# Degree-normalised graph convolution with residual connection and layer normalisation

A Trainium2 kernel in raw Bass, and a series of changes to it. Each change is traced through the code, then its result is given.

The kernel walks 16 steps over 512-wide blocks of the adjacency matrix. In each step the tensor engine multiplies 16 chunks, some from `cache`, some from the four-slot `stream` ring, into four PSUM banks, and the vector engine folds them into `out_acc`, in the last step into `stage`. Row degrees come from vector sums of kept and streamed chunks and scalar-engine sums of `natural` blocks; the gpsimd engine raises them to the power -0.5. From step `FIRST_SPLIT` to step 14, chosen chunks are split into `hi` and `lo` parts by the scalar and vector engines, over memory that earlier buffers have released. The last step transposes, adds the residual and normalises; counted semaphores order everything, and `vector_order` fixes the vector engine's sequence before the last step from a timing model.

## The reference

~~~python
import numpy as np
import jax
import jax.numpy as jnp
def _softmax(x, axis=-1):
    return jax.nn.softmax(x, axis=axis)
def _gelu(x):
    return jax.nn.gelu(x, approximate=True)
def _silu(x):
    return jax.nn.silu(x)
def _sigmoid(x):
    return jax.nn.sigmoid(x)
def _layernorm(x, axis=-1, eps=1e-05):
    m = jnp.mean(x, axis=axis, keepdims=True)
    v = jnp.var(x, axis=axis, keepdims=True)
    return (x - m) / jnp.sqrt(v + eps)
def _scatter_add(tgt, idx, src, axis=0):
    return tgt.at[idx].add(src)
def _segment_sum(src, seg, n):
    return jax.ops.segment_sum(src, seg, n)
kernel_name = 'mk_adj_resnorm_d1_adj_r2_46f6d3'
def setup_inputs(seed: int=0):
    np.random.seed(seed)
    _w = jnp.asarray
    def _rec_inputs():
        import jax
        import jax.numpy as jnp
        _gk = jax.random.key(seed)
        x = -0.000929 + 1 * jax.random.normal(jax.random.fold_in(_gk, 1), (8192, 128), jnp.float32)
        _a = jax.random.bernoulli(jax.random.fold_in(_gk, 2), 0.000488281, (8192, 8192))
        _a = jnp.logical_or(_a, jnp.swapaxes(_a, -1, -2))
        _a = jnp.logical_or(_a, jnp.eye(8192, dtype=bool))
        _af = _a.astype(jnp.float32)
        _af = _af * jax.random.uniform(jax.random.fold_in(_gk, 3), (8192, 8192), jnp.float32, 0.05, 1)
        adj = _af
        return (x, adj)
    x, adj = _rec_inputs()
    def _L0_gnn_setup():
        import jax, jax.numpy as jnp
        import numpy as np
        N, IN_F, OUT_F = (4096, 128, 128)
        key = jax.random.key(seed)
        k1, k2, k3 = jax.random.split(key, 3)
        x = jax.random.normal(k1, (N, IN_F), dtype=jnp.float32)
        adj = jax.random.uniform(k2, (N, N), dtype=jnp.float32)
        limit = np.sqrt(6.0 / (IN_F + OUT_F)).astype(np.float32)
        weight = jax.random.uniform(k3, (IN_F, OUT_F), dtype=jnp.float32, minval=-limit, maxval=limit)
        return {'x': x, 'adj': adj, 'weight': weight}
    _L0_gnn_all = _L0_gnn_setup()
    _L0_gnn_in = {k: v for k, v in _L0_gnn_all.items() if k in ('weight',)}
    del _L0_gnn_all
    return {'x': x, 'adj': adj, 'L0_gnn_weight': _L0_gnn_in['weight']}
def reference(x, adj, L0_gnn_weight):
    import jax
    import jax.numpy as jnp
    def _L0_gnn_ref(x, adj, weight):
        import jax, jax.numpy as jnp
        import numpy as np
        N, IN_F, OUT_F = (4096, 128, 128)
        degree = jnp.sum(adj, axis=1)
        d_is = degree ** (-0.5)
        normalized_adj = d_is[:, None] * adj * d_is[None, :]
        support = x @ weight
        out = normalized_adj @ support
        return out
    x = _layernorm(x + _L0_gnn_ref(x, adj, L0_gnn_weight), axis=-1)
    return x
_drawn_inputs = setup_inputs
def setup_inputs(seed=0):
    import zlib
    import numpy as np
    out = dict(_drawn_inputs(seed))
    spreads = {}
    factors = {}
    for name, (base, spread) in spreads.items():
        noise = np.random.default_rng([zlib.crc32(name.encode()), seed]).standard_normal(out[name].shape)
        drawn = base * np.exp(spread * noise) if base else spread * noise
        out[name] = jnp.asarray(drawn.astype(out[name].dtype))
    for name, factor in factors.items():
        out[name] = (out[name] * factor).astype(out[name].dtype)
    return out
~~~

## The kernel

This version passes the check below.

~~~python
from contextlib import ExitStack
import concourse.bass as bass
from concourse import mybir
F32 = mybir.dt.float32
F32R = mybir.dt.float32r
ALU = mybir.AluOpType
ACT = mybir.ActivationFunctionType
AX_X = mybir.AxisListType.X
P = 128
N = 8192
F = 128
B = 4
C = B * P
S = N // C
NEAR = 3
RING = 4
BANKS = 4
FAR_RING = 6
EPS = 1e-5
LOAD_TIME = 0.85
LOAD_LATENCY = 0.55
SUM_TIME = 0.7
SPLIT_TIME = 0.75
SPLIT_SOONER = 1.5
FOLD_LATER = 0.6
KEPT_FIRST, KEPT_STEP = 1, 3
XR = 8
X_ROW = S - 1 - 2 * NEAR
OLD = 12
TAIL = 2
FIRST_SPLIT = 11
SPLIT_AT = {k: (2, 4, 6, 7, 8, 9, 10, 11, 12, 13) for k in range(FIRST_SPLIT, S - 1)}
SPLIT_RING = 2
SPLITS = len(SPLIT_AT[FIRST_SPLIT])
CACHE_AT = [d * (d + 1) // 2 for d in range(NEAR + 1)]
CACHE_SLOTS = CACHE_AT[NEAR] + NEAR + 1
def cached_count(k):
    return 1 + min(NEAR, k)
def stream_count(k):
    return S - cached_count(k)
def stream_before(k):
    return sum(stream_count(t) for t in range(k))
def far_count(r):
    return max(0, S - 1 - NEAR - r)
def kept_count(r):
    return min(NEAR, S - 1 - r) + 1
def is_split(k, pos):
    return k in SPLIT_AT and pos in SPLIT_AT[k]
def split_index(k, pos):
    return B * (SPLITS * (k - FIRST_SPLIT) + SPLIT_AT[k].index(pos))
def split_before(k, pos):
    at = split_index(k, pos) // B - SPLIT_RING
    if at < 0:
        return None
    k = FIRST_SPLIT + at // SPLITS
    return k, SPLIT_AT[k][at % SPLITS]
def split_slot(k, pos):
    return split_index(k, pos) // B % SPLIT_RING
def load_order(k):
    kept = [("kept", d) for d in range(kept_count(k + 1))] if k + 1 < S else []
    far = [("far", n) for n in range(far_count(k + 1))] if k + 1 < S else []
    if k < 0:
        out = []
        while kept or far:
            out += kept[:1] + far[:3]
            kept, far = kept[1:], far[3:]
        return out
    streams = [("stream", m) for m in range(stream_count(k))]
    head = cached_count(k) + 1
    extras = far[:head] + kept + far[head:]
    out, room, extras = streams[:RING] + extras[:head], streams[RING:-TAIL], extras[head:]
    for i, s in enumerate(room):
        out += extras[len(extras) * i // len(room):len(extras) * (i + 1) // len(room)]
        out.append(s)
    return out + streams[-TAIL:]
def vector_order():
    order = []
    loads_end = 0.0
    end = {}
    freed = []
    last_end = 0.0
    scaled_at = 0.0
    def product(k, pos, begin):
        nonlocal last_end
        last_end = max(last_end, begin, scaled_at) + (SPLIT_TIME if is_split(k, pos) else 1)
        end[k, pos] = last_end
        order.append((last_end + FOLD_LATER, "fold", k, pos))
        if is_split(k, pos):
            order.append((last_end - SPLIT_TIME - SPLIT_SOONER, "split", k, pos))
    for k in range(S):
        row_there = last_end
        kept_there = []
        for pos in range(cached_count(k)):
            product(k, pos, last_end)
        for kind, m in load_order(k):
            begin = loads_end
            if kind == "stream" and len(freed) >= RING:
                begin = max(begin, freed[-RING])
            if kind == "kept" and (k, m) in end and k >= m:
                begin = max(begin, end[k, m])
            loads_end = begin + LOAD_TIME
            there = loads_end + LOAD_LATENCY
            if kind == "kept":
                kept_there.append(there)
            if kind == "stream":
                if k + 1 + m < S:
                    order.append((there, "stream", k, m))
                product(k, cached_count(k) + m, there)
                freed.append(last_end)
            else:
                row_there = there
        for d, there in enumerate(kept_there):
            at = max(there, end[k, KEPT_FIRST + KEPT_STEP * d])
            order.append((at, "kept", k + 1, d))
            row_there = max(row_there, at)
        if k + 1 < S:
            at = max(row_there + SUM_TIME, end[k, S - TAIL - 1]) + 0.2
            order.append((at, "degree", k + 1, 0))
            scaled_at = at + 1
    return [work for _, *work in sorted(order, key=lambda work: work[0])]
def gnn_layernorm(nc, adj_t, adj_n, x_t, x_n, weight, out):
    with ExitStack() as ctx:
        def sb(name, shape):
            return ctx.enter_context(nc.sbuf_tensor(name, shape, F32))
        def psum(name, shape):
            return ctx.enter_context(nc.psum_tensor(name, shape, F32))
        def sem(name):
            return ctx.enter_context(nc.semaphore(name))
        stream = sb("stream", [P, RING, B, C])
        cache = sb("cache", [P, CACHE_SLOTS * B * C])
        out_acc = sb("out_acc", [P, N])
        pair_sum = sb("pair_sum", [P, 2, C])
        quad_sum = sb("quad_sum", [P, 2, C])
        row_parts = sb("row_parts", [P, C])
        scaled = sb("scaled", [P, 2, B, F])
        xt = sb("xt", [P, C])
        w_sb = sb("w_sb", [P, F])
        ident = sb("ident", [P, P])
        ones = sb("ones", [P, 1])
        minus_half = sb("minus_half", [P, B])
        far_parts = sb("far_parts", [P, B, S])
        far_sum = sb("far_sum", [P, B])
        degree = sb("degree", [P, B])
        d_is = sb("d_is", [P, S, B])
        stats = sb("stats", [P, 2, B, 6])
        mean_var = sb("mean_var", [P, 2, B, 2])
        var_eps = sb("var_eps", [P, 2, B])
        rstd = sb("rstd", [P, 2, B])
        shift = sb("shift", [P, 2, B])
        row_acc_new = sb("row_acc_new", [P, S - OLD, C])
        with nc.sbuf_tensor("natural", [P, FAR_RING, C], F32) as natural:
            with nc.sbuf_tensor("row_acc_old", [P, OLD, C], F32) as row_acc_old:
                pass
        hi = ctx.enter_context(nc.sbuf_tensor("hi", [P, SPLIT_RING, B, C], F32R))
        lo = ctx.enter_context(nc.sbuf_tensor("lo", [P, SPLIT_RING, B, C], F32R))
        s_hi = ctx.enter_context(nc.sbuf_tensor("s_hi", [P, B, F], F32R))
        s_lo = ctx.enter_context(nc.sbuf_tensor("s_lo", [P, B, F], F32R))
        def row_acc(r):
            return row_acc_old[:, r, :] if r < OLD else row_acc_new[:, r - OLD, :]
        stage = row_acc_new[:, 0:2, :]
        y = row_acc_new[:, 2:4, :].rearrange("p a (b f) -> p a b f", b=B)
        result_at = (CACHE_AT[NEAR] + (X_ROW + 2) % (NEAR + 1)) * B * C
        result = cache[:, result_at:result_at + 2 * B * F]\
            .rearrange("p (a b f) -> p a b f", a=2, b=B)
        x_at = (CACHE_AT[NEAR] + X_ROW % (NEAR + 1)) * B * C
        x_res = cache[:, x_at:x_at + XR * B * F].rearrange("p (a b f) -> p a b f", a=XR, b=B)
        prod = psum("prod", [P, BANKS, C])
        support = psum("support", [P, B, F])
        deg_ps = psum("deg_ps", [P, C])
        turned = psum("turned", [P, 2, B, F])
        stream_loaded = [sem(f"stream_loaded{i}") for i in range(RING)]
        kept_loaded = [sem(f"kept_loaded{i}") for i in range(NEAR + 1)]
        natural_loaded = [sem(f"natural_loaded{i}") for i in range(FAR_RING)]
        weight_loaded = sem("weight_loaded")
        xt_loaded = sem("xt_loaded")
        xres_loaded = [sem(f"xres_loaded{i}") for i in range(XR)]
        consts_ready = sem("consts_ready")
        ident_zero = sem("ident_zero")
        chunk_multiplied = sem("chunk_multiplied")
        chunk_folded = sem("chunk_folded")
        pair_done = sem("pair_done")
        quad_done = sem("quad_done")
        row_added = sem("row_added")
        natural_summed = sem("natural_summed")
        far_reduced = sem("far_reduced")
        row_parts_ready = sem("row_parts_ready")
        hi_ready = sem("hi_ready")
        lo_ready = sem("lo_ready")
        split_multiplied = sem("split_multiplied")
        s_hi_ready = sem("s_hi_ready")
        s_lo_ready = sem("s_lo_ready")
        support_ready = sem("support_ready")
        degree_parts_ready = sem("degree_parts_ready")
        degree_ready = sem("degree_ready")
        d_is_ready = sem("d_is_ready")
        scaled_ready = sem("scaled_ready")
        turned_ready = sem("turned_ready")
        y_ready = sem("y_ready")
        stats_ready = sem("stats_ready")
        mean_ready = sem("mean_ready")
        var_ready = sem("var_ready")
        rstd_ready = sem("rstd_ready")
        shift_ready = sem("shift_ready")
        result_ready = sem("result_ready")
        stored = [sem(f"stored{i}") for i in range(2)]
        def chunk_of(k, pos):
            n = cached_count(k)
            return k - pos if pos < n else (k + 1 + pos - n) % S
        def chunk_in(k, pos):
            if pos < cached_count(k):
                r = k - pos
                at = (CACHE_AT[pos] + r % (pos + 1)) * B * C
                return (cache[:, at:at + B * C].rearrange("p (b c) -> p b c", b=B),
                        kept_loaded[pos], 16 * (r + 1))
            q = stream_before(k) + pos - cached_count(k)
            return stream[:, q % RING, :, :], stream_loaded[q % RING], 16 * (q // RING + 1)
        def wait_split_used(engine, k, pos, b):
            before = split_before(k, pos)
            if before is None:
                return
            if b == B - 1:
                engine.wait_ge(chunk_multiplied, S * before[0] + before[1] + 1)
            else:
                engine.wait_ge(split_multiplied, split_index(*before) // B * (B - 1) + b + 1)
        order = vector_order()
        sums = [("kept", 0, d) for d in range(kept_count(0))]
        sums += [tuple(work) for work in order if work[0] in ("kept", "stream")]
        summed = {work: n for n, work in enumerate(sums)}
        block = ctx.enter_context(nc.Block())
        @block.sync
        def _(sp):
            sp.dma_start(w_sb[:, :], weight).then_inc(weight_loaded, 16)
            def load_xt(r):
                if r > 0:
                    sp.wait_ge(support_ready, r)
                sp.dma_start(xt[:, :], x_t[r]).then_inc(xt_loaded, 16)
            def load_x_res(p):
                if p >= XR:
                    sp.wait_ge(y_ready, B * (p - XR + 1))
                sp.dma_start(x_res[:, p % XR, :, :], x_n[chunk_of(S - 1, p)])\
                    .then_inc(xres_loaded[p % XR], 16)
            far_seen = 0
            load_xt(0)
            for k in range(-1, S):
                if k >= 0 and k + 1 < S:
                    load_xt(k + 1)
                if k == S - 2:
                    sp.wait_ge(chunk_multiplied, S * (X_ROW + 1 + NEAR) + NEAR + 1)
                    for p in range(XR):
                        load_x_res(p)
                for kind, m in load_order(k):
                    if kind == "stream":
                        q = stream_before(k) + m
                        if q >= RING:
                            kk, mm = k, m - RING
                            while mm < 0:
                                kk -= 1
                                mm += stream_count(kk)
                            sp.wait_ge(chunk_multiplied, S * kk + cached_count(kk) + mm + 1)
                            if ("stream", kk, mm) in summed:
                                sp.wait_ge(pair_done, summed["stream", kk, mm] + 1)
                        sp.dma_start(stream[:, q % RING, :, :], adj_t[k, (k + 1 + m) % S])\
                            .then_inc(stream_loaded[q % RING], 16)
                        if k == S - 1 and m >= 3 and XR + m - 3 < S:
                            load_x_res(XR + m - 3)
                    if kind == "kept":
                        r, d = k + 1, m
                        if r - d - 1 >= 0:
                            sp.wait_ge(chunk_multiplied, S * k + d + 1)
                        if r > 0:
                            sp.wait_ge(kept_loaded[d], 16 * r)
                        at = (CACHE_AT[d] + r % (d + 1)) * B * C
                        sp.dma_start(cache[:, at:at + B * C],
                                     adj_t[r + d, r].rearrange("p b c -> p (b c)"))\
                            .then_inc(kept_loaded[d], 16)
                    if kind == "far":
                        r, n = k + 1, m
                        for b in range(B):
                            z = B * far_seen + b
                            if z >= FAR_RING:
                                sp.wait_ge(natural_summed, z - FAR_RING + 1)
                            sp.dma_start(natural[:, z % FAR_RING, :],
                                         adj_n[r, r + NEAR + 1 + n, b])\
                                .then_inc(natural_loaded[z % FAR_RING], 16)
                        far_seen += 1
        @block.gpsimd
        def _(pool):
            nc.gpsimd.memset(ident[:, :], 0.0).then_inc(ident_zero, 1)
            nc.gpsimd.memset(ones[:, :], 1.0).then_inc(consts_ready, 1)
            nc.gpsimd.memset(minus_half[:, :], -0.5).then_inc(consts_ready, 1)
            pool.wait_ge(ident_zero, 1)
            nc.gpsimd.affine_select(out=ident[:, :], in_=ident[:, :], compare_op=ALU.not_equal,
                                    fill=1.0, base=0, pattern=[[-1, P]], channel_multiplier=1)\
                .then_inc(consts_ready, 1)
            pool.wait_ge(consts_ready, 3)
            for r in range(S):
                pool.wait_ge(degree_ready, r + 1)
                nc.gpsimd.tensor_tensor(d_is[:, r, :], degree[:, :], minus_half[:, :], ALU.pow)\
                    .then_inc(d_is_ready, 1)
            for p in range(S):
                pool.wait_ge(var_ready, p + 1)
                if p >= 2:
                    pool.wait_ge(result_ready, B * (p - 1))
                nc.gpsimd.tensor_tensor(rstd[:, p % 2, :], var_eps[:, p % 2, :], minus_half[:, :],
                                        ALU.pow).then_inc(rstd_ready, 1)
        @block.scalar
        def _(act):
            far_seen = [0]
            def sum_far_chunk(r, n):
                if n == 0 and r > 0:
                    act.wait_ge(far_reduced, r)
                for b in range(B):
                    z = B * far_seen[0] + b
                    act.wait_ge(natural_loaded[z % FAR_RING], 16 * (z // FAR_RING + 1))
                    block_in = natural[:, z % FAR_RING, :]
                    nc.scalar.activation(block_in, block_in, ACT.Copy,
                                         accum_out=far_parts[:, b, n:n + 1])\
                        .then_inc(natural_summed, 1)
                far_seen[0] += 1
            def scale_support(r):
                act.wait_ge(support_ready, r + 1)
                act.wait_ge(d_is_ready, r + 1)
                if r >= 2:
                    act.wait_ge(chunk_multiplied, S * (r - 1))
                for b in range(B):
                    nc.scalar.activation(scaled[:, r % 2, b, :], support[:, b, :], ACT.Copy,
                                         scale=d_is[:, r, b:b + 1]).then_inc(scaled_ready, 1)
                if r not in SPLIT_AT:
                    return
                if r > FIRST_SPLIT:
                    act.wait_ge(chunk_multiplied, S * (r - 1) + SPLIT_AT[r - 1][-1] + 1)
                else:
                    act.wait_ge(row_parts_ready, OLD)
                    act.wait_ge(natural_summed, B * sum(far_count(t) for t in range(S)))
                act.wait_ge(scaled_ready, B * (r + 1))
                nc.scalar.activation(s_hi[:, :, :], scaled[:, r % 2, :, :], ACT.Copy)\
                    .then_inc(s_hi_ready, 1)
            def split_high(k, pos):
                if not is_split(k, pos):
                    return
                chunk, loaded, count = chunk_in(k, pos)
                act.wait_ge(loaded, count)
                for b in range(B):
                    z = split_index(k, pos) + b
                    wait_split_used(act, k, pos, b)
                    nc.scalar.activation(hi[:, split_slot(k, pos), b, :], chunk[:, b, :],
                                         ACT.Copy)\
                        .then_inc(hi_ready, 1)
            def normalise(p):
                act.wait_ge(shift_ready, p + 1)
                if p >= 2:
                    act.wait_ge(stored[p % 2], 16 * (p // 2))
                for b in range(B):
                    nc.scalar.activation(result[:, p % 2, b, :], y[:, p % 2, b, :], ACT.Identity,
                                         scale=rstd[:, p % 2, b:b + 1],
                                         bias=shift[:, p % 2, b:b + 1]).then_inc(result_ready, 1)
                act.wait_ge(result_ready, B * (p + 1))
                act.dma_start(out[chunk_of(S - 1, p)], result[:, p % 2, :, :])\
                    .then_inc(stored[p % 2], 16)
            for k in range(-1, S - 1):
                if k >= 0:
                    for pos in range(cached_count(k)):
                        split_high(k, pos)
                for kind, m in load_order(k):
                    if kind == "far":
                        sum_far_chunk(k + 1, m)
                    if kind == "stream":
                        pos = cached_count(k) + m
                        if pos == S - TAIL:
                            scale_support(k + 1)
                        split_high(k, pos)
                if k < 0:
                    scale_support(0)
            for p in range(S):
                normalise(p)
            for i in range(2):
                act.wait_ge(stored[i], 16 * (S // 2))
        @block.tensor
        def _(pe):
            def prepare(r, first=False):
                pe.wait_ge(xt_loaded, 16 * (r + 1))
                if first:
                    pe.wait_ge(weight_loaded, 16)
                    pe.wait_ge(consts_ready, 3)
                else:
                    pe.wait_ge(scaled_ready, B * r)
                for b in range(B):
                    ins = nc.tensor.matmul(support[:, b, :], xt[:, b * P:(b + 1) * P], w_sb[:, :],
                                           start=True, stop=True)
                ins.then_inc(support_ready, 1)
                pe.wait_ge(row_parts_ready, r + 1)
                if not first:
                    pe.wait_ge(degree_ready, r)
                for b in range(B):
                    ins = nc.tensor.matmul(deg_ps[:, b:b + 1], row_parts[:, b * P:(b + 1) * P],
                                           ones[:, :], start=True, stop=True)
                ins.then_inc(degree_parts_ready, 1)
            def multiply(bank, s_k, chunk):
                for b in range(B):
                    ins = nc.tensor.matmul(prod[:, bank, :], s_k[:, b, :], chunk(b),
                                           start=(b == 0), stop=(b == B - 1))
                ins.then_inc(chunk_multiplied, 1)
            def multiply_split(bank, slot, index):
                for b in range(B):
                    pe.wait_ge(lo_ready, index + b + 1)
                    nc.tensor.matmul(prod[:, bank, :], s_hi[:, b, :], hi[:, slot, b, :],
                                     start=(b == 0), stop=False)
                    nc.tensor.matmul(prod[:, bank, :], s_lo[:, b, :], hi[:, slot, b, :],
                                     start=False, stop=False)
                    ins = nc.tensor.matmul(prod[:, bank, :], s_hi[:, b, :], lo[:, slot, b, :],
                                           start=False, stop=(b == B - 1))
                    ins.then_inc(split_multiplied if b < B - 1 else chunk_multiplied, 1)
            def turn(p):
                pe.wait_ge(chunk_folded, S * (S - 1) + p + 1)
                if p >= 2:
                    pe.wait_ge(y_ready, B * (p - 1))
                for b in range(B):
                    ins = nc.tensor.transpose(turned[:, p % 2, b, :],
                                              stage[:, p % 2, b * P:(b + 1) * P], ident[:, :])
                ins.then_inc(turned_ready, 1)
            def step(k, shape_of, last=False):
                pe.wait_ge(scaled_ready, B * (k + 1))
                n = cached_count(shape_of)
                for pos in range(S):
                    if is_split(shape_of, pos):
                        if pos == SPLIT_AT[shape_of][0]:
                            pe.wait_ge(s_lo_ready, k - FIRST_SPLIT + 1)
                    elif pos < n:
                        d = pos
                        r = k - d
                        pe.wait_ge(kept_loaded[d], 16 * (r + 1))
                        at = (CACHE_AT[d] + r % (d + 1)) * (B * C)
                        chunk = lambda b: cache[:, bass.ds(at + b * C, C)]
                    else:
                        q = stream_before(shape_of) + pos - n
                        rounds = q // RING + 1 + (k - shape_of) * (stream_count(shape_of) // RING)
                        pe.wait_ge(stream_loaded[q % RING], 16 * rounds)
                        chunk = lambda b: stream[:, q % RING, b, :]
                    if shape_of > 0 or pos >= BANKS:
                        pe.wait_ge(chunk_folded, S * k + pos + 1 - BANKS)
                    if is_split(shape_of, pos):
                        index = split_index(shape_of, pos) + B * SPLITS * (k - shape_of)
                        multiply_split(pos % BANKS, split_slot(shape_of, pos), index)
                    else:
                        multiply(pos % BANKS, scaled[:, shape_of % 2], chunk)
                    if pos == S - 1 - TAIL and not last:
                        prepare(k + 1)
                    if last and pos >= 1:
                        turn(pos - 1)
            prepare(0, first=True)
            for k in range(NEAR):
                step(k, k)
            with pe.Fori(NEAR, FIRST_SPLIT, 2) as k:
                step(k, NEAR)
                step(k + 1, NEAR + 1)
            with pe.Fori(FIRST_SPLIT, S - 1, 2) as k:
                step(k, FIRST_SPLIT)
                step(k + 1, FIRST_SPLIT + 1)
            step(S - 1, S - 1, last=True)
            turn(S - 1)
        @block.vector
        def _(dve):
            added = [0]
            waiting = []
            def add_row():
                if not waiting:
                    return
                n, r, last = waiting.pop()
                dve.wait_ge(quad_done, n + 1)
                if added[0]:
                    dve.wait_ge(row_added, added[0])
                if last and r > 0:
                    dve.wait_ge(degree_parts_ready, r)
                ins = nc.vector.tensor_tensor(row_parts[:, :] if last else row_acc(r),
                                              row_acc(r), quad_sum[:, n % 2, :], ALU.add)
                ins.then_inc(row_parts_ready if last else row_added, 1)
                if not last:
                    added[0] += 1
            def sum_chunk(n, chunk, r, first, last):
                if n:
                    dve.wait_ge(quad_done, n)
                nc.vector.tensor_tensor(pair_sum[:, :, :], chunk[:, 0:2, :], chunk[:, 2:4, :],
                                        ALU.add).then_inc(pair_done, 1)
                if added[0]:
                    dve.wait_ge(row_added, added[0])
                add_row()
                dve.wait_ge(pair_done, n + 1)
                nc.vector.tensor_tensor(row_acc(r) if first else quad_sum[:, n % 2, :],
                                        pair_sum[:, 0, :], pair_sum[:, 1, :],
                                        ALU.add).then_inc(quad_done, 1)
                if not first:
                    waiting.append((n, r, last))
                if last:
                    add_row()
            def fold(k, pos):
                i = chunk_of(k, pos)
                dve.wait_ge(chunk_multiplied, S * k + pos + 1)
                acc = out_acc[:, i * C:(i + 1) * C]
                if k == 0:
                    ins = nc.vector.tensor_copy(acc, prod[:, pos % BANKS, :])
                else:
                    dve.wait_ge(chunk_folded, S * k + pos - (S - BANKS) + 1)
                    target = acc
                    if k == S - 1:
                        target = stage[:, pos % 2, :]
                        if pos >= 2:
                            dve.wait_ge(turned_ready, pos - 1)
                    ins = nc.vector.tensor_tensor(target, prod[:, pos % BANKS, :], acc, ALU.add)
                ins.then_inc(chunk_folded, 1)
            def split_low(k, pos):
                if pos == SPLIT_AT[k][0]:
                    dve.wait_ge(s_hi_ready, k - FIRST_SPLIT + 1)
                    if k > FIRST_SPLIT:
                        dve.wait_ge(chunk_multiplied, S * (k - 1) + SPLIT_AT[k - 1][-1] + 1)
                    nc.vector.tensor_tensor(s_lo[:, :, :], scaled[:, k % 2, :, :],
                                            s_hi[:, :, :].bitcast(F32), ALU.subtract)\
                        .then_inc(s_lo_ready, 1)
                chunk, loaded, count = chunk_in(k, pos)
                dve.wait_ge(loaded, count)
                for b in range(B):
                    z = split_index(k, pos) + b
                    dve.wait_ge(hi_ready, z + 1)
                    wait_split_used(dve, k, pos, b)
                    slot = split_slot(k, pos)
                    nc.vector.tensor_tensor(lo[:, slot, b, :], chunk[:, b, :],
                                            hi[:, slot, b, :].bitcast(F32), ALU.subtract)\
                        .then_inc(lo_ready, 1)
            def sum_far(r):
                dve.wait_ge(natural_summed, B * sum(far_count(t) for t in range(r + 1)))
                nc.vector.tensor_reduce(far_sum[:, :], far_parts[:, :, 0:far_count(r)], AX_X,
                                        ALU.add).then_inc(far_reduced, 1)
            def finish_degree(r):
                dve.wait_ge(degree_parts_ready, r + 1)
                if r > 0:
                    dve.wait_ge(d_is_ready, r)
                if far_count(r):
                    dve.wait_ge(far_reduced, r + 1)
                    ins = nc.vector.tensor_tensor(degree[:, :], deg_ps[:, 0:B], far_sum[:, :],
                                                  ALU.add)
                else:
                    ins = nc.vector.tensor_copy(degree[:, :], deg_ps[:, 0:B])
                ins.then_inc(degree_ready, 1)
            def sum_kept(r, d):
                dve.wait_ge(kept_loaded[d], 16 * (r + 1))
                at = (CACHE_AT[d] + r % (d + 1)) * B * C
                slot = cache[:, at:at + B * C]\
                    .rearrange("p (b c) -> p b c", b=B)
                sum_chunk(summed["kept", r, d], slot, r, r == 0 and d == 0,
                          d == kept_count(r) - 1)
            def sum_stream(k, m):
                q = stream_before(k) + m
                dve.wait_ge(stream_loaded[q % RING], 16 * (q // RING + 1))
                sum_chunk(summed["stream", k, m], stream[:, q % RING, :, :], k + 1 + m, k == 0,
                          False)
            for d in range(kept_count(0)):
                sum_kept(0, d)
            sum_far(0)
            finish_degree(0)
            last_step = order.index(["fold", S - 1, 0])
            for what, a, b in order[:last_step]:
                if what == "kept":
                    sum_kept(a, b)
                if what == "stream":
                    sum_stream(a, b)
                if what == "fold":
                    fold(a, b)
                if what == "split":
                    split_low(a, b)
                if what == "degree":
                    if far_count(a):
                        sum_far(a)
                    finish_degree(a)
            def residual(p):
                i = chunk_of(S - 1, p)
                dve.wait_ge(turned_ready, p + 1)
                dve.wait_ge(xres_loaded[p % XR], 16 * (p // XR + 1))
                if p >= 2:
                    dve.wait_ge(result_ready, B * (p - 1))
                for b in range(B):
                    nc.vector.scalar_tensor_tensor(
                        out=y[:, p % 2, b, :], in0=turned[:, p % 2, b, :],
                        scalar=d_is[:, i, b:b + 1], in1=x_res[:, p % XR, b, :],
                        op0=ALU.mult, op1=ALU.add).then_inc(y_ready, 1)
                for b in range(B):
                    dve.wait_ge(y_ready, B * p + b + 1)
                    nc.vector.bn_stats(stats[:, p % 2, b, :], y[:, p % 2, b, :])\
                        .then_inc(stats_ready, 1)
                for b in range(B):
                    dve.wait_ge(stats_ready, B * p + b + 1)
                    nc.vector.bn_aggr(mean_var[:, p % 2, b, :], stats[:, p % 2, b, :])\
                        .then_inc(mean_ready, 1)
                dve.wait_ge(mean_ready, B * (p + 1))
                nc.vector.tensor_scalar(var_eps[:, p % 2, :], mean_var[:, p % 2, :, 1], EPS, None,
                                        ALU.add).then_inc(var_ready, 1)
            def shift_mean(p):
                dve.wait_ge(rstd_ready, p + 1)
                nc.vector.scalar_tensor_tensor(
                    out=shift[:, p % 2, :], in0=mean_var[:, p % 2, :, 0], scalar=-1.0,
                    in1=rstd[:, p % 2, :], op0=ALU.mult, op1=ALU.mult).then_inc(shift_ready, 1)
            for p in range(S):
                fold(S - 1, p)
                if p >= 2:
                    shift_mean(p - 2)
                if p >= 1:
                    residual(p - 1)
            shift_mean(S - 2)
            residual(S - 1)
            shift_mean(S - 1)
def kernel(x, adj, L0_gnn_weight):
    import numpy as np
    import concourse.bacc as bacc
    from concourse.bass_utils import run_bass_kernel_spmd
    x, adj = np.asarray(x), np.asarray(adj)
    blocks = adj.reshape(S, B, P, S, B, P)
    arrays = {
        "adj_t": np.ascontiguousarray(blocks.transpose(3, 0, 5, 4, 1, 2)).reshape(S, S, P, B, C),
        "adj_n": np.ascontiguousarray(blocks.transpose(0, 3, 1, 2, 4, 5)).reshape(S, S, B, P, C),
        "x_t": np.ascontiguousarray(x.reshape(S, C, F).transpose(0, 2, 1)),
        "x_n": np.ascontiguousarray(x.reshape(S, B, P, F).transpose(0, 2, 1, 3)),
        "weight": np.ascontiguousarray(L0_gnn_weight),
    }
    nc = bacc.Bacc("TRN2", target_bir_lowering=False, num_devices=1)
    aps = {name: nc.dram_tensor(name, a.shape, F32, kind="ExternalInput").ap()
           for name, a in arrays.items()}
    out = nc.dram_tensor("out", (S, P, B, F), F32, kind="ExternalOutput").ap()
    gnn_layernorm(nc, out=out, **aps)
    got = run_bass_kernel_spmd(nc, [arrays], core_ids=[0]).results[0]["out"]
    return np.ascontiguousarray(got.transpose(0, 2, 1, 3)).reshape(N, F)
~~~

## The check

Each version is built for the chip and then run in the instruction-level simulator with its race detector on. The run must end, and the outputs must be finite and agree with the reference within bounds. A version can fail by a data race (a PSUM bank conflict among them), a semaphore race, a deadlock, NaN or inf, wrong values, a read of memory that it has not written, or a refusal by the build. The simulator fills memory that was never written with NaN and refuses most reads of bytes that still belong to an earlier tile.

## Change 1, to the kernel above

~~~diff
--- before.py
+++ after.py
@@ -21,15 +21,14 @@
 LOAD_LATENCY = 0.55
 SUM_TIME = 0.7
 SPLIT_TIME = 0.75
-SPLIT_SOONER = 1.5
+SPLIT_SOONER = 0.8
 FOLD_LATER = 0.6
-KEPT_FIRST, KEPT_STEP = 1, 3
-XR = 8
+XR = 4
 X_ROW = S - 1 - 2 * NEAR
 OLD = 12
 TAIL = 2
 FIRST_SPLIT = 11
-SPLIT_AT = {k: (2, 4, 6, 7, 8, 9, 10, 11, 12, 13) for k in range(FIRST_SPLIT, S - 1)}
+SPLIT_AT = {k: [1, 2, 4, 6, 8, 9, 11, 13] for k in range(FIRST_SPLIT, S - 1)}
 SPLIT_RING = 2
 SPLITS = len(SPLIT_AT[FIRST_SPLIT])
 CACHE_AT = [d * (d + 1) // 2 for d in range(NEAR + 1)]
@@ -47,7 +46,7 @@
 def is_split(k, pos):
     return k in SPLIT_AT and pos in SPLIT_AT[k]
 def split_index(k, pos):
-    return B * (SPLITS * (k - FIRST_SPLIT) + SPLIT_AT[k].index(pos))
+    return B * (SPLITS * (k - FIRST_SPLIT) + SPLIT_AT[FIRST_SPLIT].index(pos))
 def split_before(k, pos):
     at = split_index(k, pos) // B - SPLIT_RING
     if at < 0:
@@ -89,7 +88,6 @@
             order.append((last_end - SPLIT_TIME - SPLIT_SOONER, "split", k, pos))
     for k in range(S):
         row_there = last_end
-        kept_there = []
         for pos in range(cached_count(k)):
             product(k, pos, last_end)
         for kind, m in load_order(k):
@@ -101,7 +99,7 @@
             loads_end = begin + LOAD_TIME
             there = loads_end + LOAD_LATENCY
             if kind == "kept":
-                kept_there.append(there)
+                order.append((there, "kept", k + 1, m))
             if kind == "stream":
                 if k + 1 + m < S:
                     order.append((there, "stream", k, m))
@@ -109,10 +107,6 @@
                 freed.append(last_end)
             else:
                 row_there = there
-        for d, there in enumerate(kept_there):
-            at = max(there, end[k, KEPT_FIRST + KEPT_STEP * d])
-            order.append((at, "kept", k + 1, d))
-            row_there = max(row_there, at)
         if k + 1 < S:
             at = max(row_there + SUM_TIME, end[k, S - TAIL - 1]) + 0.2
             order.append((at, "degree", k + 1, 0))
@@ -159,7 +153,7 @@
             return row_acc_old[:, r, :] if r < OLD else row_acc_new[:, r - OLD, :]
         stage = row_acc_new[:, 0:2, :]
         y = row_acc_new[:, 2:4, :].rearrange("p a (b f) -> p a b f", b=B)
-        result_at = (CACHE_AT[NEAR] + (X_ROW + 2) % (NEAR + 1)) * B * C
+        result_at = (CACHE_AT[NEAR] + (X_ROW + 1) % (NEAR + 1)) * B * C
         result = cache[:, result_at:result_at + 2 * B * F]\
             .rearrange("p (a b f) -> p a b f", a=2, b=B)
         x_at = (CACHE_AT[NEAR] + X_ROW % (NEAR + 1)) * B * C
@@ -222,10 +216,13 @@
                 engine.wait_ge(chunk_multiplied, S * before[0] + before[1] + 1)
             else:
                 engine.wait_ge(split_multiplied, split_index(*before) // B * (B - 1) + b + 1)
-        order = vector_order()
-        sums = [("kept", 0, d) for d in range(kept_count(0))]
-        sums += [tuple(work) for work in order if work[0] in ("kept", "stream")]
-        summed = {work: n for n, work in enumerate(sums)}
+        summed = {}
+        for k in range(-1, S):
+            for kind, m in load_order(k):
+                if kind == "stream" and k + 1 + m < S:
+                    summed["stream", k, m] = len(summed)
+                if kind == "kept":
+                    summed["kept", k + 1, m] = len(summed)
         block = ctx.enter_context(nc.Block())
         @block.sync
         def _(sp):
@@ -244,11 +241,13 @@
             for k in range(-1, S):
                 if k >= 0 and k + 1 < S:
                     load_xt(k + 1)
-                if k == S - 2:
-                    sp.wait_ge(chunk_multiplied, S * (X_ROW + 1 + NEAR) + NEAR + 1)
-                    for p in range(XR):
+                if k == S - 1:
+                    sp.wait_ge(chunk_multiplied, S * (X_ROW + NEAR) + NEAR + 1)
+                    for p in range(cached_count(k)):
                         load_x_res(p)
                 for kind, m in load_order(k):
+                    if k == S - 1:
+                        load_x_res(cached_count(k) + m)
                     if kind == "stream":
                         q = stream_before(k) + m
                         if q >= RING:
@@ -261,8 +260,6 @@
                                 sp.wait_ge(pair_done, summed["stream", kk, mm] + 1)
                         sp.dma_start(stream[:, q % RING, :, :], adj_t[k, (k + 1 + m) % S])\
                             .then_inc(stream_loaded[q % RING], 16)
-                        if k == S - 1 and m >= 3 and XR + m - 3 < S:
-                            load_x_res(XR + m - 3)
                     if kind == "kept":
                         r, d = k + 1, m
                         if r - d - 1 >= 0:
@@ -371,8 +368,12 @@
                         split_high(k, pos)
                 if k < 0:
                     scale_support(0)
-            for p in range(S):
-                normalise(p)
+            LAG = 3
+            for p in range(S + LAG):
+                if p < S:
+                    split_high(S - 1, p)
+                if p >= LAG:
+                    normalise(p - LAG)
             for i in range(2):
                 act.wait_ge(stored[i], 16 * (S // 2))
         @block.tensor
@@ -556,6 +557,7 @@
                 sum_kept(0, d)
             sum_far(0)
             finish_degree(0)
+            order = vector_order()
             last_step = order.index(["fold", S - 1, 0])
             for what, a, b in order[:last_step]:
                 if what == "kept":
@@ -599,11 +601,9 @@
                     in1=rstd[:, p % 2, :], op0=ALU.mult, op1=ALU.mult).then_inc(shift_ready, 1)
             for p in range(S):
                 fold(S - 1, p)
-                if p >= 2:
-                    shift_mean(p - 2)
                 if p >= 1:
                     residual(p - 1)
-            shift_mean(S - 2)
+                    shift_mean(p - 1)
             residual(S - 1)
             shift_mean(S - 1)
 def kernel(x, adj, L0_gnn_weight):
~~~

The change resizes `x_res`, moves `result`, alters the split positions, numbers the row sums by `load_order`, and reorders the last step's residual loads and `shift_mean`. Two things are to be checked: whether the vector engine reaches `sum_kept` and `sum_stream` in the order `summed` numbers them, and whether `load_x_res` ahead of each last-step stream load waits only on `y_ready` counts reachable without that load.

In `vector_order` each load sets `loads_end = begin + LOAD_TIME`, and `begin` is never below the previous `loads_end`, so `there` grows by at least 0.85 per load. Kept and stream entries both carry `there` as key, so `sorted` leaves them in `load_order` sequence. `summed` counts the same kinds in that sequence with the same test `k + 1 + m < S`. Row 0's four sums, numbers 0 to 3, are called first. Calls and numbers agree.

In step 15 the first four `load_x_res` calls take no `y_ready` wait. Ahead of stream m, `load_x_res(4 + m)` waits for 4·(m + 1), which `residual(m)` completes. That needs `turn(m)`, issued after product m + 1. Its chunk is cached for m up to 2, and otherwise is stream m - 3, which the sync queue has already issued.

On the vector engine `residual(m)` stands behind `fold(S - 1, m + 1)`, which needs that same product. Its `result_ready` count comes from `shift_mean(m - 2)`, two iterations back. No awaited count needs stream m. `x_res` fills slot 7 of `cache`, last read by product (12, 3) at the awaited count 196, and `result` lies in slot 8, last read by product (13, 3).

Verdict: it passes the check.

Result: the version passed the check.

## Change 2, on top of change 1

~~~diff
--- before.py
+++ after.py
@@ -21,14 +21,14 @@
 LOAD_LATENCY = 0.55
 SUM_TIME = 0.7
 SPLIT_TIME = 0.75
-SPLIT_SOONER = 0.8
+SPLIT_SOONER = 1.5
 FOLD_LATER = 0.6
 XR = 4
 X_ROW = S - 1 - 2 * NEAR
 OLD = 12
 TAIL = 2
 FIRST_SPLIT = 11
-SPLIT_AT = {k: [1, 2, 4, 6, 8, 9, 11, 13] for k in range(FIRST_SPLIT, S - 1)}
+SPLIT_AT = {k: [1, 3, 5, 7, 9, 11, 13] for k in range(FIRST_SPLIT, S - 1)}
 SPLIT_RING = 2
 SPLITS = len(SPLIT_AT[FIRST_SPLIT])
 CACHE_AT = [d * (d + 1) // 2 for d in range(NEAR + 1)]
~~~

The change splits seven positions per step instead of eight and places each `split_low` earlier in the vector order through `SPLIT_SOONER`. Two things are to be checked: whether `split_slot(shape_of, pos)` in the two-step `Fori` names the slot that `split_high` and `split_low` filled in every iteration, and whether each `split_low` in `order` follows all vector work that its waits depend on.

`SPLITS` is 7, so `split_slot` gives (7·(k - 11) + i) mod 2 for the i-th split position. The `Fori` from `FIRST_SPLIT` runs k = 11 and 13 with `shape_of` 11 and 12. Steps 11 and 13 lie 14 splits apart, and so do 12 and 14. Since 14 is even, the traced slot is the one that `split_high` and `split_low` compute in both iterations.

A split entry's key is its product's end minus 2.25. At position 1 that product ends at least 2.75 after the `degree` key, so `split_low` follows `finish_degree`, which `s_hi_ready` needs, by 0.5. The slot's previous product lies at least four positions back and ends at least 3.5 earlier.

A stream chunk's load begins after the product four streams back, ending at e, so the key is at least e - 0.1. That product's sum has a key of at most e - 0.75, its own split e - 2.25, and the fold it waits on is older. All positions are below 14, so no `split_high(k, pos)` stands behind `scale_support(k + 1)`. Every dependency comes first.

Verdict: it passes the check.

Result: the version passed the check.

## Change 3, on top of change 1

~~~diff
--- before.py
+++ after.py
@@ -25,11 +25,10 @@
 FOLD_LATER = 0.6
 XR = 4
 X_ROW = S - 1 - 2 * NEAR
-OLD = 12
+OLD = 10
 TAIL = 2
 FIRST_SPLIT = 11
-SPLIT_AT = {k: [1, 2, 4, 6, 8, 9, 11, 13] for k in range(FIRST_SPLIT, S - 1)}
-SPLIT_RING = 2
+SPLIT_AT = {k: [1, 3, 5, 7, 9, 11, 13] for k in range(FIRST_SPLIT, S - 1)}
 SPLITS = len(SPLIT_AT[FIRST_SPLIT])
 CACHE_AT = [d * (d + 1) // 2 for d in range(NEAR + 1)]
 CACHE_SLOTS = CACHE_AT[NEAR] + NEAR + 1
@@ -48,13 +47,10 @@
 def split_index(k, pos):
     return B * (SPLITS * (k - FIRST_SPLIT) + SPLIT_AT[FIRST_SPLIT].index(pos))
 def split_before(k, pos):
-    at = split_index(k, pos) // B - SPLIT_RING
-    if at < 0:
-        return None
-    k = FIRST_SPLIT + at // SPLITS
-    return k, SPLIT_AT[k][at % SPLITS]
-def split_slot(k, pos):
-    return split_index(k, pos) // B % SPLIT_RING
+    at = SPLIT_AT[k].index(pos)
+    if at:
+        return k, SPLIT_AT[k][at - 1]
+    return (k - 1, SPLIT_AT[k - 1][-1]) if k > FIRST_SPLIT else None
 def load_order(k):
     kept = [("kept", d) for d in range(kept_count(k + 1))] if k + 1 < S else []
     far = [("far", n) for n in range(far_count(k + 1))] if k + 1 < S else []
@@ -122,6 +118,7 @@
             return ctx.enter_context(nc.semaphore(name))
         stream = sb("stream", [P, RING, B, C])
         cache = sb("cache", [P, CACHE_SLOTS * B * C])
+        natural = sb("natural", [P, FAR_RING, C])
         out_acc = sb("out_acc", [P, N])
         pair_sum = sb("pair_sum", [P, 2, C])
         quad_sum = sb("quad_sum", [P, 2, C])
@@ -142,20 +139,17 @@
         rstd = sb("rstd", [P, 2, B])
         shift = sb("shift", [P, 2, B])
         row_acc_new = sb("row_acc_new", [P, S - OLD, C])
-        with nc.sbuf_tensor("natural", [P, FAR_RING, C], F32) as natural:
-            with nc.sbuf_tensor("row_acc_old", [P, OLD, C], F32) as row_acc_old:
-                pass
-        hi = ctx.enter_context(nc.sbuf_tensor("hi", [P, SPLIT_RING, B, C], F32R))
-        lo = ctx.enter_context(nc.sbuf_tensor("lo", [P, SPLIT_RING, B, C], F32R))
+        with nc.sbuf_tensor("row_acc_old", [P, OLD, C], F32) as row_acc_old:
+            pass
+        hi = ctx.enter_context(nc.sbuf_tensor("hi", [P, B, C], F32R))
+        lo = ctx.enter_context(nc.sbuf_tensor("lo", [P, B, C], F32R))
         s_hi = ctx.enter_context(nc.sbuf_tensor("s_hi", [P, B, F], F32R))
         s_lo = ctx.enter_context(nc.sbuf_tensor("s_lo", [P, B, F], F32R))
         def row_acc(r):
             return row_acc_old[:, r, :] if r < OLD else row_acc_new[:, r - OLD, :]
         stage = row_acc_new[:, 0:2, :]
         y = row_acc_new[:, 2:4, :].rearrange("p a (b f) -> p a b f", b=B)
-        result_at = (CACHE_AT[NEAR] + (X_ROW + 1) % (NEAR + 1)) * B * C
-        result = cache[:, result_at:result_at + 2 * B * F]\
-            .rearrange("p (a b f) -> p a b f", a=2, b=B)
+        result = row_acc_new[:, 4:6, :].rearrange("p a (b f) -> p a b f", b=B)
         x_at = (CACHE_AT[NEAR] + X_ROW % (NEAR + 1)) * B * C
         x_res = cache[:, x_at:x_at + XR * B * F].rearrange("p (a b f) -> p a b f", a=XR, b=B)
         prod = psum("prod", [P, BANKS, C])
@@ -328,7 +322,6 @@
                     act.wait_ge(chunk_multiplied, S * (r - 1) + SPLIT_AT[r - 1][-1] + 1)
                 else:
                     act.wait_ge(row_parts_ready, OLD)
-                    act.wait_ge(natural_summed, B * sum(far_count(t) for t in range(S)))
                 act.wait_ge(scaled_ready, B * (r + 1))
                 nc.scalar.activation(s_hi[:, :, :], scaled[:, r % 2, :, :], ACT.Copy)\
                     .then_inc(s_hi_ready, 1)
@@ -340,8 +333,7 @@
                 for b in range(B):
                     z = split_index(k, pos) + b
                     wait_split_used(act, k, pos, b)
-                    nc.scalar.activation(hi[:, split_slot(k, pos), b, :], chunk[:, b, :],
-                                         ACT.Copy)\
+                    nc.scalar.activation(hi[:, b, :], chunk[:, b, :], ACT.Copy)\
                         .then_inc(hi_ready, 1)
             def normalise(p):
                 act.wait_ge(shift_ready, p + 1)
@@ -401,14 +393,14 @@
                     ins = nc.tensor.matmul(prod[:, bank, :], s_k[:, b, :], chunk(b),
                                            start=(b == 0), stop=(b == B - 1))
                 ins.then_inc(chunk_multiplied, 1)
-            def multiply_split(bank, slot, index):
+            def multiply_split(bank, index):
                 for b in range(B):
                     pe.wait_ge(lo_ready, index + b + 1)
-                    nc.tensor.matmul(prod[:, bank, :], s_hi[:, b, :], hi[:, slot, b, :],
+                    nc.tensor.matmul(prod[:, bank, :], s_hi[:, b, :], hi[:, b, :],
                                      start=(b == 0), stop=False)
-                    nc.tensor.matmul(prod[:, bank, :], s_lo[:, b, :], hi[:, slot, b, :],
+                    nc.tensor.matmul(prod[:, bank, :], s_lo[:, b, :], hi[:, b, :],
                                      start=False, stop=False)
-                    ins = nc.tensor.matmul(prod[:, bank, :], s_hi[:, b, :], lo[:, slot, b, :],
+                    ins = nc.tensor.matmul(prod[:, bank, :], s_hi[:, b, :], lo[:, b, :],
                                            start=False, stop=(b == B - 1))
                     ins.then_inc(split_multiplied if b < B - 1 else chunk_multiplied, 1)
             def turn(p):
@@ -441,7 +433,7 @@
                         pe.wait_ge(chunk_folded, S * k + pos + 1 - BANKS)
                     if is_split(shape_of, pos):
                         index = split_index(shape_of, pos) + B * SPLITS * (k - shape_of)
-                        multiply_split(pos % BANKS, split_slot(shape_of, pos), index)
+                        multiply_split(pos % BANKS, index)
                     else:
                         multiply(pos % BANKS, scaled[:, shape_of % 2], chunk)
                     if pos == S - 1 - TAIL and not last:
@@ -522,9 +514,8 @@
                     z = split_index(k, pos) + b
                     dve.wait_ge(hi_ready, z + 1)
                     wait_split_used(dve, k, pos, b)
-                    slot = split_slot(k, pos)
-                    nc.vector.tensor_tensor(lo[:, slot, b, :], chunk[:, b, :],
-                                            hi[:, slot, b, :].bitcast(F32), ALU.subtract)\
+                    nc.vector.tensor_tensor(lo[:, b, :], chunk[:, b, :],
+                                            hi[:, b, :].bitcast(F32), ALU.subtract)\
                         .then_inc(lo_ready, 1)
             def sum_far(r):
                 dve.wait_ge(natural_summed, B * sum(far_count(t) for t in range(r + 1)))
~~~

The change makes `hi` and `lo` single buffers, gives `natural` its own memory, lowers `OLD` to 10, moves `result` into `row_acc_new`, and splits seven positions. Two things are to be checked: whether `wait_split_used` with the new `split_before` holds each `hi` and `lo` block until its matmuls finish, and whether `row_parts_ready` at `OLD` covers every `row_acc_old` byte that the split buffers reuse.

In `multiply_split` three matmuls read block b, and the third, which reads `lo[:, b, :]`, carries the increment. The Trainium skill's page "TensorE: Matmul & The Clock Gate" states that matmuls complete in program order, so the increment follows every read of the block. The new `split_before` names the split directly before, across steps too. With j its running index, three increments per split make 3j + b + 1 the right count for b below 3, and `chunk_multiplied` serves b = 3. The scalar engine waits so before `hi`, the vector engine before `lo`. The vector read of `hi` is covered because the tensor engine waited for `lo_ready`. Each block is held. In `order` a `split_low` has a key at least 0.2 past the end of the split product before it, so that wait looks back.

`hi` and `lo` take 8192 bytes each, `s_hi` and `s_lo` 2048 each: 20480 bytes, exactly ten rows of `row_acc_old`. `row_parts_ready` at 10 counts the closing adds of rows 0 to 9, the last access to each. `natural` stays allocated, so its dropped wait guarded nothing here. `result` takes rows 14 and 15, both closed before step 15 is scaled. Every reused byte is covered.

Verdict: it passes the check.

Result: the version passed the check.

## Change 4, to the kernel above

~~~diff
--- before.py
+++ after.py
@@ -30,6 +30,7 @@
 TAIL = 2
 FIRST_SPLIT = 11
 SPLIT_AT = {k: (2, 4, 6, 7, 8, 9, 10, 11, 12, 13) for k in range(FIRST_SPLIT, S - 1)}
+SPLIT_AT[S - 1] = (3, 6, 9, 12)
 SPLIT_RING = 2
 SPLITS = len(SPLIT_AT[FIRST_SPLIT])
 CACHE_AT = [d * (d + 1) // 2 for d in range(NEAR + 1)]
@@ -371,8 +372,12 @@
                         split_high(k, pos)
                 if k < 0:
                     scale_support(0)
-            for p in range(S):
-                normalise(p)
+            LAG = 3
+            for p in range(S + LAG):
+                if p < S:
+                    split_high(S - 1, p)
+                if p >= LAG:
+                    normalise(p - LAG)
             for i in range(2):
                 act.wait_ge(stored[i], 16 * (S // 2))
         @block.tensor
@@ -599,6 +604,8 @@
                     in1=rstd[:, p % 2, :], op0=ALU.mult, op1=ALU.mult).then_inc(shift_ready, 1)
             for p in range(S):
                 fold(S - 1, p)
+                if is_split(S - 1, p + 2):
+                    split_low(S - 1, p + 2)
                 if p >= 2:
                     shift_mean(p - 2)
                 if p >= 1:
~~~

The change splits four positions of the last step, adding `split_high` to the scalar engine's final loop beside a delayed `normalise`, and `split_low` to the vector engine's final loop. Two things are to be checked: whether `order[:last_step]` and the final loop together run `split_low` exactly once per split position, and whether no `split_low` waits on a `split_high` queued behind a `normalise` that needs a later `shift_mean`.

`vector_order` appends a split entry for every position with `is_split`, step 15 included, keyed at the product's end minus 2.25. Let E be the end of product (15, 0). Product (15, 3) ends at E + 2.75, so its entry lies at E + 0.5. `last_step` is the fold of (15, 0), at E + 0.6. `split_low(15, 3)` therefore runs from `order[:last_step]`, and again from the final loop at p = 1. Positions 6, 9 and 12 run once.

Position 3 is `SPLIT_AT[15][0]`, so both calls write `s_lo`. The second waits for `s_hi_ready` 5 and `chunk_multiplied` 238, both already met by the first. Only the tensor engine waits on `s_lo_ready`, ahead of product (15, 3), while the vector engine has so far waited only for product (15, 1). Nothing shows the first write complete: the writes of `s_lo` race.

A second fault lies later. `split_low(15, 6)` at p = 4 waits for a `split_high` queued behind `normalise(2)`, which needs `shift_mean(2)`, called after it in the same iteration. The race at p = 1 is met first.

Verdict: it fails with a data race.

Result: the version failed with a data race.

~~~text
RaceCondition: Single-core race (core 0)
WRITE(s_lo) without proper synchronization with prior op WRITE(s_lo) which is DVE instruction #951, but this WRITE is only synchronized with DVE instructions through #948.
Prior Instruction I-7557 : DVE TensorTensor wait:S[chunk_multiplied]>=238 out=[dt.float32r@s_lo_set:[[512, 128], [1, 512]]] in=[dt.float32@scaled_set+512:[[1024, 128], [1, 512]], dt.float32@s_hi_set:[[512, 128], [1, 512]]] op=AluOpType.subtract  update:S[s_lo_ready]++1
Current Instruction I-7579 : DVE TensorTensor wait:S[chunk_multiplied]>=238 out=[dt.float32r@s_lo_set:[[512, 128], [1, 512]]] in=[dt.float32@scaled_set+512:[[1024, 128], [1, 512]], dt.float32@s_hi_set:[[512, 128], [1, 512]]] op=AluOpType.subtract  update:S[s_lo_ready]++1
~~~

## Change 5, to the kernel above

~~~diff
--- before.py
+++ after.py
@@ -30,6 +30,7 @@
 TAIL = 2
 FIRST_SPLIT = 11
 SPLIT_AT = {k: (2, 4, 6, 7, 8, 9, 10, 11, 12, 13) for k in range(FIRST_SPLIT, S - 1)}
+SPLIT_AT[S - 1] = (2, 5, 7, 9, 11, 13)
 SPLIT_RING = 2
 SPLITS = len(SPLIT_AT[FIRST_SPLIT])
 CACHE_AT = [d * (d + 1) // 2 for d in range(NEAR + 1)]
@@ -371,8 +372,12 @@
                         split_high(k, pos)
                 if k < 0:
                     scale_support(0)
-            for p in range(S):
-                normalise(p)
+            LAG = 3
+            for p in range(S + LAG):
+                if p < S:
+                    split_high(S - 1, p)
+                if p >= LAG:
+                    normalise(p - LAG)
             for i in range(2):
                 act.wait_ge(stored[i], 16 * (S // 2))
         @block.tensor
@@ -599,6 +604,8 @@
                     in1=rstd[:, p % 2, :], op0=ALU.mult, op1=ALU.mult).then_inc(shift_ready, 1)
             for p in range(S):
                 fold(S - 1, p)
+                if is_split(S - 1, p + 2):
+                    split_low(S - 1, p + 2)
                 if p >= 2:
                     shift_mean(p - 2)
                 if p >= 1:
~~~

The change splits six positions of the last step, with `split_high` interleaved with a delayed `normalise` on the scalar engine and `split_low` called in the vector engine's final loop. Two things are to be checked: whether each last-step position gets one `split_low` across `order[:last_step]` and the final loop, and whether `hi_ready` can reach each awaited count before the `shift_mean` calls behind that wait.

Split entries of step 15 enter `vector_order` like any other, at the product's end minus 2.25. With E the end of product (15, 0), product (15, 2) ends at E + 1.75, so its entry lies at E - 0.5, ahead of `last_step` at E + 0.6. `split_low(15, 2)` runs from `order[:last_step]`. At p = 0 the final loop tests `is_split(S - 1, p + 2)` and calls it again, after `fold(S - 1, 0)`.

Position 2 is `SPLIT_AT[15][0]`, so each call writes `s_lo`. The second write's waits, `s_hi_ready` 5 and `chunk_multiplied` 238, held before the first. The vector engine has also waited for `chunk_multiplied` 241, product (15, 0), but the tensor engine's `s_lo_ready` wait comes only ahead of product (15, 2). No semaphore orders the two writes of `s_lo`: a data race.

At p = 3 `split_low(15, 5)` waits for `hi_ready` 165. Its `split_high` stands behind `normalise(1)`, which needs `shift_mean(1)`, called later in that iteration. That is a second fault, a circle, reached only after the race at p = 0.

Verdict: it fails with a data race.

Result: the version failed with a data race.

~~~text
RaceCondition: Single-core race (core 0)
WRITE(s_lo) without proper synchronization with prior op WRITE(s_lo) which is DVE instruction #950, but this WRITE is only synchronized with DVE instructions through #947.
Prior Instruction I-7594 : DVE TensorTensor wait:S[chunk_multiplied]>=238 out=[dt.float32r@s_lo_set:[[512, 128], [1, 512]]] in=[dt.float32@scaled_set+512:[[1024, 128], [1, 512]], dt.float32@s_hi_set:[[512, 128], [1, 512]]] op=AluOpType.subtract  update:S[s_lo_ready]++1
Current Instruction I-7616 : DVE TensorTensor wait:S[chunk_multiplied]>=238 out=[dt.float32r@s_lo_set:[[512, 128], [1, 512]]] in=[dt.float32@scaled_set+512:[[1024, 128], [1, 512]], dt.float32@s_hi_set:[[512, 128], [1, 512]]] op=AluOpType.subtract  update:S[s_lo_ready]++1
~~~

## Change 6, on top of change 2

~~~diff
--- before.py
+++ after.py
@@ -25,7 +25,7 @@
 FOLD_LATER = 0.6
 XR = 4
 X_ROW = S - 1 - 2 * NEAR
-OLD = 12
+OLD = 10
 TAIL = 2
 FIRST_SPLIT = 11
 SPLIT_AT = {k: [1, 3, 5, 7, 9, 11, 13] for k in range(FIRST_SPLIT, S - 1)}
~~~

The change lowers `OLD` from 12 to 10, moving two row accumulators from `row_acc_old` to `row_acc_new`. Two things are to be checked: whether all tensors, with the larger `row_acc_new` and `hi`, `lo`, `s_hi` and `s_lo` at their present sizes, fit in SBUF, and whether the waits on `row_parts_ready` at `OLD` and on `natural_summed` cover every byte the split buffers reuse.

The tensors from `stream` to `shift` take 165780 bytes per partition, of which `cache` is 81920 and `stream` and `out_acc` are 32768 each. `row_acc_new` now has six rows, 12288 bytes, which makes 178068. `natural` and `row_acc_old` take 12288 + 20480 = 32768 and are released again. `hi` and `lo`, still with two slots, take 16384 each and fill that same span, up to 210836.

The Trainium skill's page "SBUF — State Buffer" gives about 208 KiB usable. About 2000 bytes remain before any alignment, while `s_hi` and `s_lo` ask for 2048 each, 4096 together. They no longer lie over released rows: the overlay shrank by two rows while `row_acc_new` below it grew by two.

The waits themselves hold. `row_parts_ready` at 10 covers rows 0 to 9, all of `row_acc_old`, and `natural_summed` at 312 covers every far block, so each released byte is guarded. Memory decides: the pair beginning with `s_hi` cannot be placed, and the build stops there before any instruction is traced.

Verdict: the build refuses it.

Result: the version was refused by the build.

~~~text
AssertionError: ran out of SBUF while allocating tensor s_hi (dt.float32r[128, 4, 128]); need 2048B, have 1920B (base=227424, top=229344)
  line 626, in kernel: gnn_layernorm(nc, out=out, **aps)
  line 150, in gnn_layernorm: s_hi = ctx.enter_context(nc.sbuf_tensor("s_hi", [P, B, F], F32R))
~~~
